# A change to a kernel

A Trainium2 kernel in raw Bass. Each change is traced through the code before it is run; then its result is given, and at the end why.

## The inputs

The reference program's inputs, by name, type and shape:

~~~text
x: float32 [64, 32, 256]
itok_B_1_198: int32 [64]
itok_B_0_7: int32 [64]
itok_B_0_6: int32 [64]
itok_B_0_15: int32 [64]
L0_cond_weights: float32 [200, 32, 32]
L0_attn_Wq: float32 [2048, 256]
L0_attn_Wk: float32 [2048, 256]
L0_attn_Wv: float32 [2048, 256]
L0_attn_Wg: float32 [2048, 256]
L0_attn_Wo: float32 [256, 2048]
L0_attn_Ws1: float32 [16, 256]
L0_attn_Ws2: float32 [1024, 16]
L0_attn_bs2: float32 [1024]
L0_attn_g_norm_weight: float32 [128]
L0_cond2_Wg: float32 [256, 1024]
L0_cond2_Wu: float32 [256, 1024]
L0_cond2_Wd: float32 [1024, 256]
L0_cond2_Ag: float32 [8, 256, 16]
L0_cond2_Bg: float32 [8, 16, 1024]
L0_cond2_Au: float32 [8, 256, 16]
L0_cond2_Bu: float32 [8, 16, 1024]
L0_cond2_Ad: float32 [8, 1024, 16]
L0_cond2_Bd: float32 [8, 16, 256]
L0_ffn_w1: float32 [682, 256]
L0_ffn_w3: float32 [682, 256]
L0_ffn_w2: float32 [256, 682]
L1_cond_W: float32 [256, 256]
L1_cond_A: float32 [8, 16, 256]
L1_cond_Bm: float32 [8, 256, 16]
L1_cond_scalings: float32 [8]
L1_attn_W_qkv: float32 [256, 768]
L1_attn_b_qkv: float32 [768]
L1_attn_W_dense: float32 [256, 256]
L1_attn_b_dense: float32 [256]
L1_cond2_W: float32 [16, 256, 256]
L1_cond2_b: float32 [16, 256]
L1_ffn_w_gate_up: float32 [1408, 256]
L1_ffn_w_down: float32 [256, 704]
~~~

## The kernel

This version passes the check below. Parts that the changes do not touch are left out, as marked.

~~~python
from contextlib import ExitStack
import concourse.bass as bass
from concourse import mybir
from concourse.bass import ds
F32 = mybir.dt.float32
F32R = mybir.dt.float32r
BF16 = mybir.dt.bfloat16
I32 = mybir.dt.int32
ALU = mybir.AluOpType
ACT = mybir.ActivationFunctionType
AX = mybir.AxisListType
P = 128
B, T, D = 64, 32, 256
BPG = P // T
# ... lines 15 to 17 left out
HQ = 4
NQ = H0 // HQ
QW = HQ * DK
SW = HQ * M0
RS = 16
RQ = 32
RW = 3 * RQ
STEPS = NQ * G
SLICE = KD * 4 * QW // G
RING = 2
PARTS = 4
LEAD = G + 1
CLAMP = 32.0
RMS_EPS = 1e-5
def attention0(nc, k, xres, x, cond, wcond, w_slices, wo, ws1, ws2b, ucol, gnorm, rope_cos, rope_sin, maskA, mask01):
    with ExitStack() as ctx:
        sb, psum, sem = k.tools(ctx)
        ident = k.ident
        TW = T * T
        WIDE = KD * 4 * QW
        PART = WIDE // PARTS
        QUAD = 4
        TOK = QUAD * P
        LAST = STEPS - 1
        hs_hi = sb("hs_hi", [P, KD, G * P], F32R)
        hs_lo = sb("hs_lo", [P, KD, G * P], F32R)
        uT = sb("uT", [RW, G * P], F32R)
        w_raw = sb("w_raw", [P, RING, SLICE])
        w_hi = sb("w_hi", [P, 2, WIDE], F32R)
        w_lo = sb("w_lo", [P, 2, WIDE], F32R)
        w_o = sb("w_o", [P, 2, HQ, D])
        w_s1 = sb("w_s1", [P, KD, RW])
        s1_hi = sb("s1_hi", [P, KD, RW], F32R)
# ... lines 51 to 58 stand in the diff
        u_col = sb("u_col", [RW, 1])
        turned = sb("turned", [P, 2, 2, 2, 2, TOK])
        flat = turned[:, :, :, :, :, :].rearrange("p b n a s t -> p (b n a s t)")
        bd = flat[:, 0:G * P].rearrange("p (g r) -> p g r", g=G)
        w_raw0 = [flat[:, 8 * TOK + j * PART:8 * TOK + (j + 1) * PART] for j in range(PARTS)]
        t1c, t1s, t2c, t2s = [sb(n, [P, TOK]) for n in ("t1c", "t1s", "t2c", "t2s")]
        v_s = sb("v_s", [P, 2, QW])
# ... lines 66 to 71 stand in the diff
        ok = sb("ok", [P, SW])
        ex = sb("ex", [P, SW])
        exz = sb("exz", [P, SW])
        mn = sb("mn", [P, HQ])
        sm = sb("sm", [P, HQ])
        sme = sb("sme", [P, HQ])
        pT_s = sb("pT_s", [P, SW])
        sq = sb("sq", [P, QW])
        ms = sb("ms", [P, HQ])
        mse = sb("mse", [P, HQ])
        mhalf = sb("mhalf", [P, HQ])
        rstd = sb("rstd", [P, HQ])
        og = sb("og", [P, QW])
        ogT_s = sb("ogT_s", [P, QW])
        PJ = [psum(f"PJ{i}", [P, QW]) for i in range(2)]
        TA = psum("TA", [P, QW])
        TB = psum("TB", [P, QW])
        AW = psum("AW", [P, QW])
        SC = psum("SC", [P, QW])
        OE = psum("OE", [P, QW])
        OO = psum("OO", [P, QW])
        chosen = v_s[0:B, :, :].rearrange("p s n -> p (s n)")
        s2_raw = [t2c[0:RW, :], t2s[0:RW, :]]
        products = [(t1c, t1s, t2c, t2s), (masked, og, sq, ogT_s)]
        scratch = nc.dram_tensor("chosen_rows", (B, TW), F32, kind="Internal").ap()
        def heads(ap, n=HQ):
            return ap.rearrange("p (h d) -> p h d", h=n)
        def pairs(ap):
            return ap.rearrange("p (a e d) -> p a e d", a=HQ // 2, e=2)
        def evens(bank):
            return bank[:, 0:2 * P].rearrange("p (a d) -> p a d", a=2)
        def twice(mask):
            return mask[:, :].unsqueeze(1).to_broadcast([P, 2, P])
        def turn_of(j):
            q = j // QUAD
            kind, pair = j % QUAD // 2, j % 2
            return q, q // QUAD % 2, kind, pair, slice(q % QUAD * TOK, (q % QUAD + 1) * TOK)
        def banks_of(j):
            return (PJ[0], PJ[1]) if j >= QUAD or j % 2 == 0 else (TA, TB)
        def products_of(j):
            return products[0 if j >= QUAD else j % 2]
        WO_AT = 4 + RING
        TURNS = QUAD * (STEPS // QUAD)
        ld = sem("ld")
        x_in = sem("x_in")
        idx_in, row_in, row_out, bd_zero, bd_in, wo_in = [sem(n) for n in "idx_in row_in row_out bd_zero bd_in wo_in".split()]
        u_high, s2_in, s2_first, s2_second = [sem(n) for n in "u_high s2_in s2_first s2_second".split()]
        w0_second, x_more = sem("w0_second"), sem("x_more")
        s1_in, s1_first, s1_second = [sem(n) for n in "s1_in s1_first s1_second".split()]
        hsT_mm, hs_first, hs_second = sem("hsT_mm"), sem("hs_first"), sem("hs_second")
        uT_mm = sem("uT_mm")
        uT_ev = sem("uT_ev")
        consts = sem("consts")
        wo_scaled = sem("wo_scaled")
        w0_in = [sem(f"w0_in{j}") for j in range(PARTS)]
        w_next = [sem("w_next_even"), sem("w_next_odd")]
        w_first, w_second = sem("w_first"), sem("w_second")
        x1_mm, x2_mm, v_mm, g_mm = sem("x1_mm"), sem("x2_mm"), sem("v_mm"), sem("g_mm")
        x1_cos, x1_sin, x2_cos, x2_sin, qk_add = [sem(n) for n in "x1_cos x1_sin x2_cos x2_sin qk_add".split()]
        s_mm, cum_mm = sem("s_mm"), sem("cum_mm")
        esT_tr, pT_tr, ogT_tr = [sem(n) for n in ("esT_tr", "pT_tr", "ogT_tr")]
# ... lines 133 to 138 stand in the diff
        w2_mm, w2_mask = sem("w2_mm"), sem("w2_mask")
        o_mm, o_sq, o_ms, o_eps, o_rstd, o_gate, o_norm = [
            sem(n) for n in ("o_mm", "o_sq", "o_ms", "o_eps", "o_rstd", "o_gate", "o_norm")]
        g_tanh, g_silu = sem("g_tanh"), sem("g_silu")
        y_mm, y_add = sem("y_mm"), sem("y_add")
        block = ctx.enter_context(nc.Block())
        LOADS = 6
        @block.sync
        def _(sp):
            sp.dma_start(idx_i[:, :], cond.unsqueeze(1)).then_inc(idx_in, 16)
            xg = x.rearrange("(g p) d -> p g d", p=P)
            sp.dma_start(w_s1[:, :, :], ws1).then_inc(s1_in, 16)
            for h in range(2):
                sp.dma_start(s2_raw[h], ws2b[:, h * QW:(h + 1) * QW]).then_inc(s2_in, 16)
            sp.dma_start(xres[:, 0:G // 2, :], xg[:, 0:G // 2, :]).then_inc(x_in, 16)
            sp.dma_start(xres[:, G // 2:G, :], xg[:, G // 2:G, :]).then_inc(x_more, 16)
            sp.wait_ge(row_in, 16)
            sp.dma_start(scratch, chosen).then_inc(row_out, 16)
            sp.wait_ge(row_out, 16)
            sp.wait_ge(bd_zero, 1)
            for b in range(BPG):
                blk = slice(b * T, (b + 1) * T)
                sp.dma_start(bd[blk, :, blk], scratch.rearrange("(g b) (a c) -> b a g c", b=BPG, a=T)[b]).then_inc(bd_in, 16)
            sp.dma_start(u_col[:, :], ucol).then_inc(ld, 16)
            for to, of in ((cosb, rope_cos), (sinb, rope_sin), (mA, maskA), (m01, mask01), (gn_col, gnorm)):
                sp.dma_start(to[:, :], of).then_inc(ld, 16)
            sp.dma_start(w_raw[:, G % RING, :], w_slices[G, :, :]).then_inc(w_next[G % RING], 16)
            sp.dma_start(w_o[:, :, :, :].rearrange("p s h d -> p (s h) d"), wo[:, 0:2 * HQ, :]).then_inc(wo_in, 16)
            for n in range(LEAD, STEPS):
                m = (n - WO_AT) // G
                if n % G == WO_AT % G and 2 <= m < NQ:
# ... lines 170 to 174 left out
        @block.gpsimd
        def _(pool):
            pool.memset(bd, 0.0).then_inc(bd_zero, 1)
            pool.wait_ge(idx_in, 16)
            pool.indirect_dma_start(chosen, None, wcond.rearrange("w a c -> w (a c)"),
                                    bass.IndirectOffsetOnAxis(ap=idx_i[:, 0:1], axis=0)).then_inc(row_in, 16)
            pool.memset(mhalf[:, :], -0.5).then_inc(consts, 1)
            pool.wait_ge(consts, 1)
            def split(n):
                slot, cols = n // G % 2, slice(n % G * SLICE, (n % G + 1) * SLICE)
                pool.wait_ge(w_first, n - G + PARTS + 1)
                pool.tensor_tensor(w_lo[:, slot, cols], w_raw[:, n % RING, :], w_hi[:, slot, cols].bitcast(F32),
                                   ALU.subtract).then_inc(w_second, 1)
            def rotate(j):
                q, _, kind, pair, _ = turn_of(j)
                to = turned[:, q % 2, kind, pair, :, :]
                if q >= 2:
                    pool.wait_ge(a_mm, QUAD * (q - 1))
                pool.wait_ge(x2_sin, j + 1)
                x1c, x1s, x2c, x2s = products_of(j)
                pool.tensor_tensor(to[:, 0, :], x1c[:, :], x2s[:, :], ALU.subtract)
                pool.tensor_tensor(to[:, 1, :], x2c[:, :], x1s[:, :], ALU.add).then_inc(qk_add, 1)
            def norm(i):
                pool.wait_ge(o_eps, i + 1)
                pool.tensor_tensor(rstd[:, :], mse[:, :], mhalf[:, :], ALU.pow).then_inc(o_rstd, 1)
                pool.wait_ge(o_rstd, i + 1)
                pool.wait_ge(o_gate, i + 1)
                pool.tensor_tensor(heads(og[:, :]), heads(og[:, :]),
                                   rstd[:, :].unsqueeze(2).to_broadcast([P, HQ, DK]), ALU.mult).then_inc(o_norm, 1)
            for j in range(PARTS // 2, PARTS):
                cols = slice(j * PART, (j + 1) * PART)
# ... lines 206 to 212 stand in the diff
            pool.wait_ge(wo_in, 16)
            def scale_out(m):
                w = w_o[:, m % 2, :, :]
                pool.tensor_scalar(w, w, gn_col[:, 0:1], 0.5, ALU.mult, ALU.mult).then_inc(wo_scaled, 1)
            scale_out(0)
            scale_out(1)
            for i in range(STEPS):
                if i >= 1:
                    norm(i - 1)
# ... lines 222 to 227 stand in the diff
                    split(LEAD + i)
                m = i // G + 1
                if i % G == 12 and 2 <= m < NQ:
                    pool.wait_ge(wo_in, 16 * m)
                    scale_out(m)
            norm(LAST)
        @block.tensor
        def _(pe):
            banks = (PJ[0], PJ[1], TA, TB, AW, SC, OE, OO)
            pe.wait_ge(x_in, 16)
            pe.wait_ge(bd_in, 16 * BPG)
            for g in range(G):
                if g == G // 2:
                    pe.wait_ge(x_more, 16)
                for c in range(KD):
                    m = pe.matmul(banks[g // 2][:, (g % 2 * KD + c) * P:(g % 2 * KD + c + 1) * P],
                                  xres[:, g, c * P:(c + 1) * P], bd[:, g, :], start=True, stop=True)
                if g % 2:
                    m.then_inc(hsT_mm, 1)
            def low_rank():
                pe.wait_ge(s1_second, 1)
                terms = [(c, w, h) for c in range(KD) for w, h in ((s1_hi, hs_hi), (s1_hi, hs_lo), (s1_lo, hs_hi))]
                for n, bank in enumerate((AW, SC, OE, OO)):
                    pe.wait_ge(hs_second, n + 5)
                    for j, (c, w, h) in enumerate(terms):
                        m = pe.matmul(bank[0:RW, :], w[:, c, :], h[:, c, n * 512:(n + 1) * 512],
                                      start=(j == 0), stop=(j == len(terms) - 1))
                    m.then_inc(uT_mm, 1)
            def quarter(j, half, done, part=slice(0, None)):
                _, slot, kind, pair, toks = turn_of(j)
                terms = [(c, w, h) for c in range(KD) for w, h in ((w_hi, hs_hi), (w_hi, hs_lo), (w_lo, hs_hi))]
                for n, (c, w, h) in list(enumerate(terms))[part]:
                    a = (kind * KD + c) * QW + (pair * 2 + half) * P
                    m = pe.matmul(banks_of(j)[half][:, :], w[:, slot, a:a + P], h[:, c, toks],
# ... lines 262 to 264 left out
            def project(i, kind, bank, done, part=slice(0, None)):
                slot, toks = i // G % 2, slice(i % G * P, (i % G + 1) * P)
                terms = [(c, h, w) for c in range(KD) for h, w in ((hs_hi, w_hi), (hs_lo, w_hi), (hs_hi, w_lo))]
                for n, (c, h, w) in list(enumerate(terms))[part]:
                    a = (kind * KD + c) * QW
                    m = pe.matmul(bank[:, :], h[:, c, toks], w[:, slot, a:a + QW], start=(n == 0), stop=(n == len(terms) - 1))
                if part.stop is None:
                    m.then_inc(done, 1)
            def x1(i):
                j = QUAD + i
                if j < TURNS:
                    pe.wait_ge(v_ev, i + 1)
                    if j >= G:
                        pe.wait_ge(w_second, j // G * G + 1 - G // 2)
                    quarter(j, 0, x1_mm)
            def x2(i, part):
                j = QUAD + i
                if j < TURNS:
                    if part.start == 0:
                        pe.wait_ge(g_silu, i + 1)
                    quarter(j, 1, x2_mm, part)
            def proj_v(i, part):
                if part.start == 0:
                    pe.wait_ge(x1_sin, min(QUAD + i, TURNS))
                    pe.wait_ge(v_ev, i)
                    pe.wait_ge(w_second, i // G * G + 1)
                project(i, 2, PJ[0], v_mm, part)
            def proj_g(i, part):
                if part.start == 0:
                    pe.wait_ge(x2_sin, min(QUAD + i, TURNS))
                    pe.wait_ge(g_silu, i)
                project(i, 3, PJ[1], g_mm, part)
            def slots(i):
                pe.wait_ge(z_rec, i * 2)
                n = i // G
# ... lines 300 to 307 stand in the diff
                m.then_inc(done, 1)
            def turn_es(i):
                pe.wait_ge(s_exp, i + 1)
                pe.wait_ge(ogT_ev, i - 1) if i >= 2 else None
                pe.wait_ge(qk_add, QUAD) if i == 0 else None
                turn(TB, es, SW // P, esT_tr)
            def scores(i):
                q, toks = i // QUAD, slice(i % QUAD * P, (i % QUAD + 1) * P)
                pe.wait_ge(qk_add, QUAD * (q + 1))
                pe.wait_ge(w2_mask, i)
                for a in range(2):
                    for s in range(2):
                        for e in range(2):
                            rows = slice(e * M0, (e + 1) * M0)
                            m = pe.matmul([AW, TA][e][:, a * P:(a + 1) * P], turned[rows, q % 2, 1, a, s, toks],
                                          turned[rows, q % 2, 0, a, s, toks], start=(s == 0), stop=(s == 1))
                m.then_inc(a_mm, 1)
            def slot_scores(i):
                pe.wait_ge(a_mask, i + 1)
                pe.wait_ge(ok_z, i)
                for h in range(HQ):
                    for b in range(BPG):
                        toks = slice(b * T, (b + 1) * T)
                        m = pe.matmul(OE[toks, h * M0:(h + 1) * M0], masked[toks, h * P + b * T:h * P + (b + 1) * T],
                                      es[toks, h * M0:(h + 1) * M0], start=True, stop=True, tile_position=(b * T, b * T))
                m.then_inc(ok_mm, 1)
            def turn_og(i):
                pe.wait_ge(esT_ev, min(i + 2, STEPS))
                pe.wait_ge(o_norm, i + 1)
                turn(TB, og, HQ, ogT_tr)
            def heads_out(i):
                pe.wait_ge(ogT_ev, i + 1)
# ... lines 340 to 345 left out
            def turn_p(i):
                pe.wait_ge(p_z, i + 1)
                turn(TA, exz, SW // P, pT_tr)
            def slot_weights(i):
                pe.wait_ge(pT_ev, i + 1)
                pe.wait_ge(esT_ev, i + 1)
                pe.wait_ge(y_add, i - 1) if i >= 2 else None
                for h in range(HQ):
                    rows, col = slice(h % 2 * M0, (h % 2 + 1) * M0), slice(h // 2 * P, (h // 2 + 1) * P)
                    m = pe.matmul([AW, TA][h % 2][:, col], esT_s[rows, col], pT_s[rows, col], start=True, stop=True)
                m.then_inc(w2_mm, 1)
            def values(i):
                pe.wait_ge(w2_mask, i + 1)
                pe.wait_ge(v_ev, i + 1)
                pe.wait_ge(o_gate, i)
                pe.wait_ge(o_sq, i)
                for h in range(HQ):
                    m = pe.matmul(OO[:, h * P:(h + 1) * P], masked[:, h * P:(h + 1) * P], v_s[:, i % 2, h * P:(h + 1) * P],
                                  start=True, stop=True)
                m.then_inc(o_mm, 1)
            A = slice(0, None)
            pe.wait_ge(w0_second, PARTS // 2)
            pe.wait_ge(hs_second, 4)
            for j in range(2):
                quarter(j, 0, x1_mm)
                quarter(j, 1, x2_mm)
            low_rank()
            for j in range(2, QUAD):
                pe.wait_ge(x1_sin, j - 1)
                quarter(j, 0, x1_mm)
                pe.wait_ge(x2_sin, j - 1)
                quarter(j, 1, x2_mm)
            pe.wait_ge(uT_ev, 4)
            pe.wait_ge(s2_second, 2)
            slots(0)
# ... lines 381 to 386 stand in the diff
                more = i < LAST
                if i >= 1:
                    values(i - 1)
                scores(i)
                x1(i)
                if more:
                    slots(i + 1)
                slot_scores(i)
                if i >= 2:
# ... lines 396 to 406 stand in the diff
                    turn_es(i + 1)
                    proj_g(i + 1, A)
            values(LAST)
            heads_out(LAST - 1)
            turn_og(LAST)
            heads_out(LAST)
        @block.scalar
        def _(act):
            def copy(out_, in_, ready, n, done):
                act.wait_ge(ready, n)
                act.activation(out_, in_, ACT.Copy).then_inc(done, 1)
            def v_out(i):
# ... lines 419 to 425 stand in the diff
            def g_t(i):
                act.wait_ge(g_mm, i + 1)
                act.wait_ge(o_gate, i - 1) if i >= 2 else None
                act.activation(gs[:, i % 2, :], PJ[1][:, :], ACT.Tanh, scale=0.5).then_inc(g_tanh, 1)
            def split(n):
                slot, cols = n // G % 2, slice(n % G * SLICE, (n % G + 1) * SLICE)
                act.wait_ge(w_next[n % RING], 16 * ((n - G) // RING + 1))
                act.activation(w_hi[:, slot, cols], w_raw[:, n % RING, :], ACT.Copy).then_inc(w_first, 1)
            for j in range(PARTS):
                part = slice(j * G // PARTS, (j + 1) * G // PARTS)
                act.dma_start(w_raw0[j].rearrange("p (g n) -> p g n", n=SLICE),
                              w_slices[part, :, :].rearrange("g p n -> p g n")).then_inc(w0_in[j], 16)
            act.wait_ge(s1_in, 16)
            act.activation(s1_hi[:, :, :], w_s1[:, :, :], ACT.Copy).then_inc(s1_first, 1)
            act.wait_ge(s2_in, 32)
            for h in range(2):
                act.activation(w_s2[:, h * QW:(h + 1) * QW], s2_raw[h], ACT.Copy).then_inc(s2_first, 1)
            def w_high(j):
                act.wait_ge(w0_in[j], 16)
                act.activation(w_hi[:, 0, j * PART:(j + 1) * PART], w_raw0[j], ACT.Copy).then_inc(w_first, 1)
            w_high(0)
            w_high(1)
            for n, bank in enumerate((PJ[0], PJ[1], TA, TB, AW, SC, OE, OO)):
                act.wait_ge(hsT_mm, n + 1)
                act.activation(hs_hi[:, :, 2 * n * P:(2 * n + 2) * P].rearrange("p c (g r) -> p g c r", g=2),
                               bank[:, :].rearrange("p (g c r) -> p g c r", g=2, c=KD), ACT.Copy).then_inc(hs_first, 1)
            w_high(2)
            w_high(3)
            act.wait_ge(ld, 16 * LOADS)
# ... lines 455 to 460 stand in the diff
            esT_out(0)
            split(G)
            def square(i):
                act.wait_ge(o_mm, i + 1)
                act.wait_ge(o_ms, i)
                act.activation(sq[:, :], OO[:, :], ACT.Square).then_inc(o_sq, 1)
            def ogT_out(i):
                act.wait_ge(y_mm, i)
                copy(ogT_s[:, :], TB[:, :], ogT_tr, i + 1, ogT_ev)
            for i in range(STEPS):
                more = i < LAST
                if i >= 1:
                    square(i - 1)
                if LEAD + i < STEPS:
                    split(LEAD + i)
                act.wait_ge(ok_min, i + 1)
                act.wait_ge(p_z, i)
                act.wait_ge(p_sum, i)
                for h in range(HQ):
                    cols = slice(h * M0, (h + 1) * M0)
                    act.activation(ex[:, cols], ok[:, cols], ACT.Exp, scale=-1.0, bias=mn[:, h:h + 1]).then_inc(ok_exp, 1)
                if more:
                    s_e(i + 1)
                act.wait_ge(w2_mm, i)
                copy(pT_s[:, :], TA[:, 0:SW], pT_tr, i + 1, pT_ev)
                if i >= 1:
                    ogT_out(i - 1)
                if more:
                    v_out(i + 1)
                    esT_out(i + 1)
                    g_t(i + 1)
            square(LAST)
            ogT_out(LAST)
        @block.vector
        def _(dve):
            dve.wait_ge(s1_first, 1)
            dve.tensor_tensor(s1_lo[:, :, :], w_s1[:, :, :], s1_hi[:, :, :].bitcast(F32), ALU.subtract).then_inc(s1_second, 1)
            low = slice(2 * RQ, RW)
            dve.wait_ge(s2_first, 2)
            for h in range(2):
                cols = slice(h * QW, (h + 1) * QW)
                dve.tensor_tensor(w_s2[low, cols], s2_raw[h][low, :], w_s2[low, cols].bitcast(F32), ALU.subtract).then_inc(s2_second, 1)
            for j in range(PARTS // 2):
                cols = slice(j * PART, (j + 1) * PART)
                dve.wait_ge(w_first, j + 1)
                dve.tensor_tensor(w_lo[:, 0, cols], w_raw0[j], w_hi[:, 0, cols].bitcast(F32), ALU.subtract).then_inc(w0_second, 1)
            for n, bank in enumerate((PJ[0], PJ[1], TA, TB, AW, SC, OE, OO)):
                dve.wait_ge(hs_first, n + 1)
                cols = slice(2 * n * P, (2 * n + 2) * P)
                dve.tensor_tensor(hs_lo[:, :, cols].rearrange("p c (g r) -> p g c r", g=2),
                                  bank[:, :].rearrange("p (g c r) -> p g c r", g=2, c=KD),
                                  hs_hi[:, :, cols].bitcast(F32).rearrange("p c (g r) -> p g c r", g=2),
# ... lines 513 to 531 stand in the diff
                dve.wait_ge(p_z, i)
                cols = slice(half * SW // 2, (half + 1) * SW // 2)
                dve.reciprocal(enz[:, cols], SC[:, SW:2 * SW][:, cols]).then_inc(z_rec, 1)
            def silu(i):
                dve.wait_ge(g_tanh, i + 1)
                dve.scalar_tensor_tensor(out=gs[:, i % 2, :], in0=gs[:, i % 2, :], scalar=1.0, in1=PJ[1][:, :],
                                         op0=ALU.add, op1=ALU.mult).then_inc(g_silu, 1)
            def y_out(i):
                dve.wait_ge(y_mm, i + 1)
                dve.tensor_tensor(xres[:, i % G, :], AW[:, 2 * P:2 * P + D], xres[:, i % G, :], ALU.add).then_inc(y_add, 1)
            def gated(i):
                dve.wait_ge(g_silu, i + 1)
                dve.wait_ge(o_sq, i + 1)
                dve.wait_ge(ogT_tr, i)
                dve.tensor_tensor(og[:, :], OO[:, :], gs[:, i % 2, :], ALU.mult).then_inc(o_gate, 1)
            def u_low(n):
                dve.wait_ge(u_high, n + 1)
                rows, cols = slice(RQ, RQ + RS), slice(n * 512, (n + 1) * 512)
                dve.tensor_tensor(uT[rows, cols], (AW, SC, OE, OO)[n][rows, :], uT[rows, cols].bitcast(F32),
                                  ALU.subtract).then_inc(uT_ev, 1)
            def norm_sum(i):
                dve.wait_ge(o_sq, i + 1)
                dve.tensor_reduce(ms[:, :], heads(sq[:, :]), AX.X, ALU.add).then_inc(o_ms, 1)
                dve.wait_ge(o_ms, i + 1)
                dve.wait_ge(p_eps, i + 1)
                dve.wait_ge(o_rstd, i)
                dve.scalar_tensor_tensor(out=mse[:, :], in0=ms[:, :], scalar=1.0 / DK, in1=sme[:, :],
                                         op0=ALU.mult, op1=ALU.add).then_inc(o_eps, 1)
            for j in range(QUAD):
                x1_by_cos(j)
                x1_by_sin(j)
                x2_by_both(j)
# ... lines 564 to 569 left out
            for i in range(STEPS):
                j, more = QUAD + i, i < LAST
# ... lines 572 to 584 left out
                dve.scalar_tensor_tensor(out=ok[:, :], in0=OE[:, 0:SW], scalar=-1.0, in1=enz[:, :],
# ... lines 586 to 588 left out
                if more:
# ... lines 590 to 602 left out
                if more:
# ... lines 604 to 606 left out
                for odd, bank in enumerate((AW, TA)):
                    m = dve.tensor_tensor(pairs(masked[:, :])[:, :, odd, :], evens(bank), twice(m01), ALU.mult)
                m.then_inc(w2_mask, 1)
            y_out(LAST - 1)
            gated(LAST)
            norm_sum(LAST)
            y_out(LAST)
def mlp0(nc, k, xres, raw, following, idx, wg, wu, wd, ag, au, ad, bg, bu, bd, w1, w3, w2):
# ... lines 615 to 625 left out
    with ExitStack() as ctx:
        sb, psum, sem = k.tools(ctx)
# ... lines 628 to 649 left out
        bank = [psum(f"m{i}", [P, W]) for i in range(8)]
# ... lines 651 to 676 left out
        def low(eng, n, done):
            eng.wait_ge(w_first, n + 1)
            for r, _, hi, lo in parts_of(n):
                m = eng.tensor_tensor(lo, r, hi.bitcast(F32), ALU.subtract)
            m.then_inc(done, 1)
        def high(act, n):
            act.wait_ge(w_in[n], 16 * len(pieces[n]))
            for r, _, hi, _ in parts_of(n):
                m = act.activation(hi, r, ACT.Copy)
# ... lines 686 to 704 left out
        def h_low(eng, n, m, s, first, second):
            eng.wait_ge(first, n)
            eng.tensor_tensor(hT[1][s, m % 2, :], h[s, m % 2, :], hT[0][s, m % 2, :].bitcast(F32),
                              ALU.subtract).then_inc(second, 1)
        @block.gpsimd
        def _(pool):
            pool.memset(ones[:, :], 1.0).then_inc(ones_set, 1)
            pool.memset(sums[:, :], 0.0).then_inc(ones_set, 1)
            def u_low(i):
                pool.wait_ge(u_first, i + 1)
                pool.tensor_tensor(ug_p[1][:, :], ugm[:, :], ug_p[0][:, :].bitcast(F32), ALU.subtract)
                pool.tensor_tensor(uu_p[1][:, :], uum[:, :], uu_p[0][:, :].bitcast(F32), ALU.subtract).then_inc(u_second, 1)
# ... lines 717 to 731 left out
        def _(pe):
            def product(out_, w, x, cols, start, stop):
                for j, (a, b) in enumerate(((0, 0), (1, 0), (0, 1))):
                    q = pe.matmul(out_, w[a][cols], x[b], start=start and j == 0, stop=stop and j == 2)
# ... lines 736 to 845 left out
        def _(act):
            def xT_out(i):
                act.wait_ge(xT_tr, i + 1)
                for c in range(KD):
                    m = act.activation(xT[0][:, c, :], bank[c][:, :], ACT.Copy)
                m.then_inc(xT_first, 1)
            def u_high(i):
                act.wait_ge(u_mask, i + 1)
                act.activation(ug_p[0][:, :], ugm[:, :], ACT.Copy)
                act.activation(uu_p[0][:, :], uum[:, :], ACT.Copy).then_inc(u_first, 1)
            def h_high(n, m, s, ready, first, used, start=None):
# ... lines 857 to 861 left out
                act.activation(hT[0][s, m % 2, :], h[s, m % 2, :], ACT.Copy).then_inc(first, 1)
            def step(i, nxt=True):
# ... lines 864 to 872 left out
                act.activation(adm_p[0][:, :], adm[:, :], ACT.Copy).then_inc(ad_first, 1)
# ... lines 874 to 876 left out
                for c in range(KD):
                    m = act.activation(zT[0][:, c, :], bank[4 + c][:, :], ACT.Copy, scale=0.5)
# ... lines 879 to 896 left out
        def _(dve):
            def spread(i):
                return hot[:, ds(i * BS, BS)].unsqueeze(2).to_broadcast([P, BS, T])
# ... lines 900 to 903 left out
            def xT_low(i):
                dve.wait_ge(xT_first, i + 1)
                for c in range(KD):
                    m = dve.tensor_tensor(xT[1][:, c, :], bank[c][:, :], xT[0][:, c, :].bitcast(F32), ALU.subtract)
# ... lines 908 to 929 left out
            def ternary(to, w, col, p=P):
# ... lines 931 to 933 left out
                return dve.tensor_tensor(to, to.bitcast(F32), w, ALU.subtract)
# ... lines 935 to 958 left out
            def step(i, nxt=True, far=True):
# ... lines 960 to 976 left out
                dve.tensor_tensor(adm_p[1][:, :], adm[:, :], adm_p[0][:, :].bitcast(F32), ALU.subtract).then_inc(ad_second, 1)
# ... lines 978 to 980 left out
                for c in range(KD):
                    m = dve.scalar_tensor_tensor(out=zT[1][:, c, :], in0=bank[4 + c][:, :], scalar=0.5,
                                                 in1=zT[0][:, c, :].bitcast(F32), op0=ALU.mult, op1=ALU.subtract)
# ... lines 984 to 1029 left out
def attention1(nc, k, xres, here, last):
    idx_i, wc_s, aa_s, bm_s, scal_s, wqkv_s, bqkv_s, wden_s, bden_s, cneg_s, rcos_s, rsin_s = here
    HD, NH = 16, 16
    with ExitStack() as ctx:
        sb, psum, sem = k.tools(ctx)
# ... lines 1035 to 1049 left out
        (following_in, b_add, idx_cast, hot_set, x_copy, xT_tr, xT_ev, a_mm, a_mask, c_mm, cT_ev, qk_mm, v_mm, qk_add,
         v_add, r_cos, r_sin, r_sum, qT_tr, kT_tr, qT_ev, kT_ev, s_mm, s_cut, s_max, s_sub, s_exp, s_sum, s_rec, e_tr,
         o_mm, o_nrm, oT_tr, oT_ev, y_mm, y_add, pads) = [sem("a1_" + n) for n in (
            "following_in b_add idx_cast hot_set x_copy xT_tr xT_ev a_mm a_mask c_mm cT_ev qk_mm v_mm qk_add "
            "v_add r_cos r_sin r_sum qT_tr kT_tr qT_ev kT_ev s_mm s_cut s_max s_sub s_exp s_sum s_rec e_tr "
# ... lines 1055 to 1075 left out
        def _(pool):
            pool.memset(qk[:, :, :], 0.0).then_inc(pads, 1)
            def front(g):
# ... lines 1079 to 1081 left out
                cos = rcos_s[:, :].unsqueeze(1).to_broadcast([P, 2 * NH, 4])
                sin = rsin_s[:, :].rearrange("p (s d) -> p s d", s=2).unsqueeze(1).to_broadcast([P, 2 * NH, 2, 2])
# ... lines 1084 to 1101 left out
            pool.tensor_copy(last.hot_t[:, :, :], last.hot[:, :].unsqueeze(2).to_broadcast([last.BR, B, T])).then_inc(e_hot, 1)
# ... lines 1103 to 1105 left out
            pool.tensor_tensor(last.be_s[low, :], last.be_raw[low, :], last.be_s[low, :].bitcast(F32), ALU.subtract).then_inc(e_bias, 1)
# ... lines 1107 to 1220 left out
        def _(act):
            def x_out(g):
                act.activation(x_st[:, :], xres[:, ds(g, 1), :].rearrange("p a d -> p (a d)"), ACT.Copy).then_inc(x_copy, 1)
            def xT_out(g):
                act.wait_ge(xT_tr, g + 1)
                act.activation(xT[:, :, :].rearrange("p c r -> p (c r)"), A[:, 0:D], ACT.Copy).then_inc(xT_ev, 1)
            def c_out(g):
                act.wait_ge(c_mm, g + 1)
                act.activation(cT[:, :, :].rearrange("p c r -> p (c r)"), A[:, 0:D], ACT.Copy).then_inc(cT_ev, 1)
            def qk_out(g):
                for t_, bank, tr, ev in ((qT, QK, qT_tr, qT_ev), (kT, KT, kT_tr, kT_ev)):
                    act.wait_ge(tr, g + 1)
                    act.wait_ge(s_mm, g)
                    act.activation(t_[:, :, :].rearrange("p c r -> p (c r)"), bank[:, :], ACT.Copy).then_inc(ev, 1)
            def soft(g):
                act.wait_ge(s_sub, g + 1)
                act.activation(ex[:, :, :], sh[:, :, :], ACT.Exp, scale=HD ** -0.5).then_inc(s_exp, 1)
            def oT_out(g):
                act.wait_ge(oT_tr, g + 1)
                act.activation(oT[:, :, :].rearrange("p c r -> p (c r)"), O[:, 0:D], ACT.Copy).then_inc(oT_ev, 1)
# ... lines 1241 to 1266 left out
        def _(dve):
# ... lines 1268 to 1274 left out
            def choose(g):
                dve.wait_ge(a_mm, g + 1)
                dve.tensor_tensor(am_[:, :].rearrange("p (b t) -> p b t", t=T), A[:, 0:P].rearrange("p (b t) -> p b t", t=T),
                                  hot[:, ds(g * BPG, BPG)].unsqueeze(2).to_broadcast([P, BPG, T]), ALU.mult).then_inc(a_mask, 1)
# ... lines 1279 to 1284 left out
            def cut(g):
                dve.wait_ge(s_mm, g + 1)
                dve.tensor_tensor(s[:, :, :].rearrange("p (r a) j -> p r a j", r=4),
                                  S[:, :, 0:4 * T].rearrange("p r (a j) -> p r a j", a=4),
                                  cneg_s[:, :].unsqueeze(1).unsqueeze(1).to_broadcast([P, 4, 4, T]), ALU.add).then_inc(s_cut, 1)
            def soft(g):
# ... lines 1291 to 1293 left out
                dve.tensor_tensor(sh[:, :, :], s[:, :, :], mx[:, :].unsqueeze(2).to_broadcast([P, NH, T]),
                                  ALU.subtract).then_inc(s_sub, 1)
            def turn_e(g):
                dve.wait_ge(s_exp, g + 1)
# ... lines 1298 to 1302 left out
            def o_out(g):
                dve.wait_ge(o_mm, g + 1)
                dve.wait_ge(s_rec, g + 1)
                dve.tensor_tensor(heads(o[:, :]), heads(O[:, 0:D]), rs[:, :].unsqueeze(2).to_broadcast([P, NH, HD]),
# ... lines 1307 to 1377 left out
def mlp1(nc, k, xres, out, last):
# ... lines 1379 to 1383 left out
    with ExitStack() as ctx:
        sb, psum, sem = k.tools(ctx)
# ... lines 1386 to 1546 left out
        def _(act):
            def xT_out(g):
# ... lines 1549 to 1551 left out
                act.activation(xT[:, g % 2, :, :].rearrange("p c r -> p (c r)"), XY[:, 0:D], ACT.Copy).then_inc(xT_ev, 1)
            def yT_out(g):
                act.wait_ge(y_tr, g + 1)
                act.activation(yqT[:, g % 2, :, :].rearrange("p c r -> p (c r)"), XY[:, D:2 * D], ACT.Copy,
# ... lines 1556 to 1561 left out
            def hT_out(g):
                act.wait_ge(h_tr, g + 1)
                act.activation(hqT[:, g % 2, :, :].rearrange("p c r -> p (c r)"), HT[:, 0:HC * P], ACT.Copy,
                               bias=-RND).then_inc(hT_ev, 1)
            def w1_high(c):
                for n, (a, b) in enumerate(BANKS):
                    act.wait_ge(w_tr, c * NB + n + 1)
                    for x, y, f in parts(a, b):
                        m = act.activation(w1_hi[:, c, x:y], turned(c, x, y), ACT.Copy, scale=f)
# ... lines 1571 to 1578 left out
            act.activation(w2qT[:, 0:HC - 1, 0:P], GU[:, 0:(HC - 1) * P].rearrange("p (m c) -> p m c", c=P), ACT.Copy, bias=-RND)
            act.activation(w2qT[0:hw[-1], HC - 1, 0:P], GU[0:hw[-1], (HC - 1) * P:HC * P], ACT.Copy, bias=-RND).then_inc(w2_first, 1)
# ... lines 1581 to 1591 left out
        def _(dve):
            def w1_low(c):
                for n, (a, b) in enumerate(BANKS):
                    dve.wait_ge(w_hi, c * NB + n + 1)
                    for x, y, f in parts(a, b):
                        m = dve.scalar_tensor_tensor(out=w1_lo[:, c, x:y], in0=turned(c, x, y), scalar=f,
                                                     in1=w1_hi[:, c, x:y].bitcast(F32), op0=ALU.mult, op1=ALU.subtract)
# ... lines 1599 to 1666 left out
            def sb(name, shape, dt=F32):
                return ctx.enter_context(nc.sbuf_tensor(name, shape, dt))
            def psum(name, shape, dt=F32):
                return ctx.enter_context(nc.psum_tensor(name, shape, dt))
            def sem(name):
                made.append(nc.alloc_semaphore(name=name))
                return made[-1]
# ... lines 1674 to 1680 left out
        sb, _, sem = tools(whole)
# ... lines 1682 to 1706 left out
def layout(i):
    import numpy as np
# ... lines 1709 to 1712 left out
    by_half = np.arange(QW).reshape(HQ // 2, 2, 2, DK // 2).transpose(0, 2, 1, 3).ravel()
    w = np.stack([rows(i["L0_attn_W" + c].T).reshape(P, KD, NQ, QW)[..., by_half if c in "qk" else slice(None)] for c in "qkvg"], 3)
    slices = w.transpose(2, 0, 3, 1, 4).reshape(NQ, P, G, SLICE).transpose(0, 2, 1, 3).reshape(STEPS, P, SLICE)
    s1, s2 = np.zeros((D, RW), np.float32), np.zeros((RW, H0 * M0), np.float32)
# ... lines 1717 to 1719 left out
        if n != 1:
            s2[n * RQ + RS] = i["L0_attn_bs2"]
    NH1 = 16
    by_part = np.arange(3 * D).reshape(NH1, 3, D // NH1).transpose(1, 0, 2).ravel()
    return {
        "x": i["x"].reshape(B * T, D), "cond": i["itok_B_1_198"], "wcond": i["L0_cond_weights"],
        "w_slices": slices,
        "wo": rows(i["L0_attn_Wo"].T), "ws1": rows(s1),
        "ws2b": s2,
        "gnorm": i["L0_attn_g_norm_weight"].reshape(DK, 1),
        "ada0": i["itok_B_0_7"],
        "wg": rows(i["L0_cond2_Wg"]), "wu": rows(i["L0_cond2_Wu"]), "wd": rows(i["L0_cond2_Wd"]),
        "ag": ranks(i["L0_cond2_Ag"]), "au": ranks(i["L0_cond2_Au"]), "ad": ranks(i["L0_cond2_Ad"]),
        "bg": i["L0_cond2_Bg"].reshape(P, -1), "bu": i["L0_cond2_Bu"].reshape(P, -1), "bd": i["L0_cond2_Bd"].reshape(P, -1),
        "w1": rows(i["L0_ffn_w1"].T), "w3": rows(i["L0_ffn_w3"].T), "w2": i["L0_ffn_w2"].T,
        "ada1": i["itok_B_0_6"],
        "wc": rows(i["L1_cond_W"].T), "aa": rows(i["L1_cond_A"].reshape(P, D).T),
        "bm": i["L1_cond_Bm"].transpose(0, 2, 1).reshape(P, D), "scal": np.repeat(i["L1_cond_scalings"], 16).reshape(P, 1),
        "wqkv1": rows(i["L1_attn_W_qkv"][:, by_part]), "bqkv1": i["L1_attn_b_qkv"][by_part],
        "wden": rows(i["L1_attn_W_dense"]), "bden": i["L1_attn_b_dense"],
        "expert": i["itok_B_0_15"],
        "we": i["L1_cond2_W"].reshape(-1, KD, P, D).transpose(0, 2, 1, 3), "be": np.concatenate([i["L1_cond2_b"]] * 3),
        "w1i": i["L1_ffn_w_gate_up"], "w2i": i["L1_ffn_w_down"],
    }
def constants():
    import numpy as np
    def rotary(width):
        inv = 1.0 / np.float32(10000.0) ** (np.arange(0, width, 2, dtype=np.float32) / width)
        angle = np.arange(T, dtype=np.float32)[:, None] * inv[None].astype(np.float32)
        c, s = np.cos(angle), np.sin(angle)
        return np.tile(np.concatenate([c, c], 1), (BPG, 1)), np.tile(np.concatenate([-s, s], 1), (BPG, 1))
# ... lines 1751 to 1757 stand in the diff
        "identity": np.eye(P, dtype=np.float32), "ucol": (np.arange(RW) % (2 * RQ) == RS).astype(np.float32).reshape(RW, 1),
        "slot": np.where(np.arange(3 * 16) // 16 == 1, -1, np.arange(3 * 16) % 16).astype(np.float32).reshape(3 * 16, 1),
        "pcol": (np.arange(P) // 16).astype(np.float32).reshape(P, 1), "prow": np.arange(P, dtype=np.float32).reshape(P, 1),
        "rope_cos": np.cos(turn0), "rope_sin": np.sin(turn0),
        "mask_scale": seen * np.float32(DK ** -0.5), "mask01": seen,
        "cneg": np.tile(later, (BPG, 1)), "rcos1": cos1, "rsin1": sin1,
    }
def kernel(**inputs):
    import numpy as np
    import concourse.bacc as bacc
    from concourse.bass_utils import run_bass_kernel_spmd
    nc = bacc.Bacc("TRN2", target_bir_lowering=False, num_devices=1)
    arrays, aps = {}, {}
    for name, a in {**layout({n: np.asarray(v) for n, v in inputs.items()}), **constants()}.items():
        a = np.ascontiguousarray(a)
        arrays[f"in_{name}"] = a
        aps[name] = nc.dram_tensor(f"in_{name}", a.shape, mybir.dt.from_np(a.dtype), kind="ExternalInput").ap()
    out = nc.dram_tensor("out_rows", (B * T, D), F32, kind="ExternalOutput").ap()
    build(nc, aps, out)
    r = run_bass_kernel_spmd(nc, [arrays], core_ids=[0])
    return r.results[0]["out_rows"].reshape(B, T, D)
~~~

## The check

Each version is built for the chip and then run in the instruction-level simulator with its race detector on. The run must end, and the outputs must be finite and agree with the reference within bounds. A version can fail by a data race, a semaphore race, a deadlock, NaN or inf, wrong values, a read of memory that it has not written, or a refusal by the build. The simulator fills memory that was never written with NaN and refuses most reads of bytes that still belong to an earlier tile.

## Change 1, to the kernel above

~~~diff
--- before.py
+++ after.py
@@ -51,8 +51,8 @@
         s1_lo = sb("s1_lo", [P, KD, RW], F32R)
         w_s2 = sb("w_s2", [RW, H0 * M0], F32R)
         gn_col = sb("gn_col", [P, 1])
-        cosb = sb("cosb", [P, TOK])
-        sinb = sb("sinb", [P, TOK])
+        cosb = sb("cosb", [P, T])
+        sinb = sb("sinb", [P, T])
         mA = sb("mA", [P, P])
         m01 = sb("m01", [P, P])
         idx_i = sb("idx_i", [B, 1], I32)
@@ -66,6 +66,9 @@
         gs = sb("gs", [P, 2, QW])
         sclip = sb("sclip", [P, SW])
         es = sb("es", [P, SW])
+        m01_r = sb("m01_r", [P, P], F32R)
+        es_hi = sb("es_hi", [P, SW], F32R)
+        es_lo = sb("es_lo", [P, SW], F32R)
         enz = sb("enz", [P, SW])
         esT_s = sb("esT_s", [P, SW])
         masked = sb("masked", [P, QW])
@@ -133,6 +136,7 @@
         esT_ev, pT_ev, ogT_ev = [sem(n) for n in ("esT_ev", "pT_ev", "ogT_ev")]
         v_ev = sem("v_ev")
         s_clip, s_exp, z_rec = sem("s_clip"), sem("s_exp"), sem("z_rec")
+        s_first, s_second, m01_in = sem("s_first"), sem("s_second"), sem("m01_in")
         a_mm, a_mask = sem("a_mm"), sem("a_mask")
         ok_mm, ok_z, ok_min, ok_exp = [sem(n) for n in ("ok_mm", "ok_z", "ok_min", "ok_exp")]
         p_sum, p_eps, p_z = sem("p_sum"), sem("p_eps"), sem("p_z")
@@ -206,7 +210,13 @@
                 pool.wait_ge(w_first, j + 1)
                 m = pool.tensor_tensor(w_lo[:, 0, cols], w_raw0[j], w_hi[:, 0, cols].bitcast(F32), ALU.subtract)
             m.then_inc(w_second, 1)
+            def slots_low(i):
+                pool.wait_ge(s_first, i + 1)
+                pool.wait_ge(cum_mm, i)
+                pool.tensor_tensor(es_lo[:, :], es[:, :], es_hi[:, :].bitcast(F32), ALU.subtract).then_inc(s_second, 1)
             for j in range(QUAD):
+                if j == QUAD - 1:
+                    slots_low(0)
                 rotate(j)
             split(G)
             pool.wait_ge(ld, 16 * LOADS)
@@ -222,6 +232,8 @@
                 pool.wait_ge(ok_exp, HQ * (i + 1))
                 pool.wait_ge(pT_tr, i)
                 pool.tensor_tensor(exz[:, :], ex[:, :], enz[:, :], ALU.mult).then_inc(p_z, 1)
+                if i < LAST:
+                    slots_low(i + 1)
                 if QUAD + i < TURNS:
                     rotate(QUAD + i)
                 if LEAD + i < STEPS:
@@ -300,8 +312,9 @@
                 pe.matmul(SC[:, 0:SW], uT[:, i % G * P:(i % G + 1) * P], w_s2[:, n * SW:(n + 1) * SW],
                           start=True, stop=True).then_inc(s_mm, 1)
             def running(i):
-                pe.wait_ge(s_exp, i + 1)
-                pe.matmul(SC[:, SW:2 * SW], m01[:, :], es[:, :], start=True, stop=True).then_inc(cum_mm, 1)
+                pe.wait_ge(s_second, i + 1)
+                pe.matmul(SC[:, SW:2 * SW], m01_r[:, :], es_hi[:, :], start=True, stop=False)
+                pe.matmul(SC[:, SW:2 * SW], m01_r[:, :], es_lo[:, :], start=False, stop=True).then_inc(cum_mm, 1)
             def turn(bank, src, n, done):
                 for h in range(n):
                     m = pe.transpose(bank[:, h * P:(h + 1) * P], src[:, h * P:(h + 1) * P], ident[:, :])
@@ -381,6 +394,7 @@
             proj_v(0, A)
             proj_g(0, A)
             pe.wait_ge(ld, 16 * LOADS)
+            pe.wait_ge(m01_in, 1)
             running(0)
             turn_es(0)
             for i in range(STEPS):
@@ -396,11 +410,10 @@
                     heads_out(i - 2)
                 x2(i, A)
                 turn_p(i)
-                if more:
-                    running(i + 1)
                 if i >= 1:
                     turn_og(i - 1)
                 if more:
+                    running(i + 1)
                     proj_v(i + 1, A)
                 slot_weights(i)
                 if more:
@@ -419,7 +432,10 @@
                 copy(v_s[:, i % 2, :], PJ[0][:, :], v_mm, i + 1, v_ev)
             def s_e(i):
                 act.wait_ge(s_clip, i + 1)
+                act.wait_ge(s_second, i)
                 act.activation(es[:, :], sclip[:, :], ACT.Exp).then_inc(s_exp, 1)
+                act.wait_ge(cum_mm, i)
+                act.activation(es_hi[:, :], sclip[:, :], ACT.Exp).then_inc(s_first, 1)
             def esT_out(i):
                 act.wait_ge(w2_mm, i)
                 copy(esT_s[:, :], TB[:, 0:SW], esT_tr, i + 1, esT_ev)
@@ -455,6 +471,7 @@
             for n, bank in enumerate((AW, SC, OE, OO)):
                 act.wait_ge(uT_mm, n + 1)
                 act.activation(uT[:, n * 512:(n + 1) * 512], bank[0:RW, :], ACT.Identity, bias=u_col[:, 0:1]).then_inc(u_high, 1)
+            act.activation(m01_r[:, :], m01[:, :], ACT.Copy).then_inc(m01_in, 1)
             s_e(0)
             v_out(0)
             g_t(0)
@@ -513,19 +530,23 @@
                                   ALU.subtract).then_inc(hs_second, 1)
             dve.wait_ge(ld, 16 * LOADS)
             dve.wait_ge(s2_second, 2)
+            def turned_by(out_, bank, table):
+                by = "p (b t) -> p b t"
+                return dve.tensor_tensor(out_.rearrange(by, t=T), bank[:, :].rearrange(by, t=T),
+                                         table[:, :].unsqueeze(1).to_broadcast([P, TOK // T, T]), ALU.mult)
             def x1_by_cos(j):
                 dve.wait_ge(x1_mm, j + 1)
                 dve.wait_ge(qk_add, j if j >= QUAD else max(j - 1, 0))
-                dve.tensor_tensor(products_of(j)[0][:, :], banks_of(j)[0][:, :], cosb[:, :], ALU.mult).then_inc(x1_cos, 1)
+                turned_by(products_of(j)[0][:, :], banks_of(j)[0], cosb).then_inc(x1_cos, 1)
             def x1_by_sin(j):
-                dve.tensor_tensor(products_of(j)[1][:, :], banks_of(j)[0][:, :], sinb[:, :], ALU.mult).then_inc(x1_sin, 1)
+                turned_by(products_of(j)[1][:, :], banks_of(j)[0], sinb).then_inc(x1_sin, 1)
             def x2_by_both(j):
                 dve.wait_ge(x2_mm, j + 1)
-                dve.tensor_tensor(products_of(j)[2][:, :], banks_of(j)[1][:, :], cosb[:, :], ALU.mult).then_inc(x2_cos, 1)
-                dve.tensor_tensor(products_of(j)[3][:, :], banks_of(j)[1][:, :], sinb[:, :], ALU.mult).then_inc(x2_sin, 1)
+                turned_by(products_of(j)[2][:, :], banks_of(j)[1], cosb).then_inc(x2_cos, 1)
+                turned_by(products_of(j)[3][:, :], banks_of(j)[1], sinb).then_inc(x2_sin, 1)
             def clip(i):
                 dve.wait_ge(s_mm, i + 1)
-                dve.wait_ge(s_exp, i)
+                dve.wait_ge(s_first, i)
                 dve.tensor_scalar(sclip[:, :], SC[:, 0:SW], CLAMP, -CLAMP, ALU.min, ALU.max).then_inc(s_clip, 1)
             def z(i, half):
                 dve.wait_ge(cum_mm, i + 1)
@@ -1751,7 +1772,7 @@
     j, t = np.arange(P)[:, None], np.arange(P)[None]
     seen = ((j // T == t // T) & (j <= t)).astype(np.float32)
     inv0 = 1.0 / np.float32(10000.0) ** (np.arange(0, DK, 2, dtype=np.float32) / DK)
-    turn0 = np.tile((np.arange(T, dtype=np.float32)[:, None] * inv0[None].astype(np.float32)).T, (2, QW // T))
+    turn0 = np.tile((np.arange(T, dtype=np.float32)[:, None] * inv0[None].astype(np.float32)).T, (2, 1))
     cos1, sin1 = rotary(4)
     later = np.where(np.arange(T)[None] > np.arange(T)[:, None], np.float32(-1e30), np.float32(0))
     return {
~~~

### Trace

1. Hunks in order.
 - `cosb`/`sinb` shrink from `[P, TOK]` to `[P, T]`.
 - New SBUF `m01_r`, `es_hi`, `es_lo` (F32R).
 - New semaphores `s_first`, `s_second`, `m01_in`.
 - Pool gains `slots_low`, called with 0 before `rotate(3)` and with i+1 after the `exz` product of trip i.
 - `running` becomes two F32R matmuls into `SC[:, SW:2*SW]`, gated by `s_second`.
 - PE gains a wait on `m01_in` before `running(0)`.
 - `running(i + 1)` moves behind `turn_og(i - 1)`.
 - `s_e` gains two waits and a second Exp into `es_hi`.
 - ACT writes `m01_r`.
 - The DVE rotation products read the table through a broadcast, and `clip` waits on `s_first` instead of `s_exp`.
 - The host table `turn0` is tiled `(2, 1)`.

2. Shapes. `turn(TB, es, SW // P, ...)` and `esT_s[rows, col]`, with two columns of P for four heads, give SW = 256 and M0 = 64. `QW` fills a 512-word bank, so DK = 128. `inv0` has 64 entries, and `(T x 64).T` is 64 x 32. Tiling by `(2, 1)` gives 128 x 32, which matches `[P, T]` in the DMA `sp.dma_start(to[:, :], of)`. The old table repeated those 32 columns 16 times. Do the values agree? In `turned_by`, column b*32+t of the bank meets `table[:, t]`, with shape [128, 16, 32] on all three operands (TOK // T = 16). The old column b*32+t held the same number. One input is PSUM and the other SBUF, so the rule of at most one PSUM tensor on VectorE holds.

3. Space. The tables free 2 * 480 * 4 = 3840 bytes per partition. The new tiles take 512 + 1024 + 1024 = 2560. SBUF use falls.

4. Operand kinds. `m01_r` is written by an ACT Copy into F32R, as `s1_hi` is; `es_hi` by an Exp into F32R; `es_lo` by a Pool subtract into F32R, as `w_lo` is. Pool touches only SBUF here. Both matmul operands are F32R, 128 x 128 against 128 x 256, within one bank. Is precision lost? `m01_r` holds 0 and 1, which survive rounding. `es_hi` is the rounded Exp of the same `sclip` that gave `es`, so hi + lo rebuilds `es` closely. The values stay finite, since the clamp is 32.

5. PSUM accumulation in SC. The first matmul has `start=True` and the second `start=False`, back to back on PE with nothing between. The Trainium skill's PSUM page says a starting matmul clears the written bits of the whole bank on its quadrants. `slots` uses SC's other half, but as a closed single matmul, so no open sum is cleared. The second matmul finds its columns' bits set by the first and adds.

6. First reads. `m01_r`: ACT writes it after `act.wait_ge(ld, 16 * LOADS)`, and `m01` is among the six loads; PE waits `m01_in` 1 before `running(0)`. `es`, `es_hi`: `slots_low(0)` waits `s_first` 1, raised by the second Exp. Is the first Exp finished by then? ScalarE is a strict FIFO, and `s_first` is attached to the later engine instruction, so completion of the second follows that of the first. `es_lo`: PE waits `s_second` 1.

7. Overwrites of `es`. `s_e(i+1)` runs in ACT trip i after `ok_min` ≥ i+1. The printed DVE op forms `ok` from OE, so `slot_scores(i)` precedes it (the exact wait is in left-out lines). `turn_es(i)` sits earlier on PE, where matmuls complete in program order. The new Pool reader, `slots_low(i)`, is covered by `act.wait_ge(s_second, i)` inside `s_e`, which for i+1 asks for i+1. For i = 0 that is `s_second` ≥ 1, after `slots_low(0)`.

8. Overwrites of `es_hi` and `es_lo`. Before `es_hi` for index 1, ACT waits `cum_mm` ≥ 1, meaning both matmuls of `running(0)`, and `s_second` ≥ 1 covers the Pool read. Before `es_lo` for index 1, Pool waits `cum_mm` ≥ 1. For index LAST the same counts stand at LAST. `sclip` is read twice now; `clip(i)` waits `s_first` ≥ i, which covers both Exps of i-1.

9. SC bank collisions. `running(i+1)` writes SC while DVE could read it in `clip(i+1)` or `z(i, half)`. `s_second` i+2 needs `s_first` i+2, which needs `s_clip` i+2, so the clip is done. `slots(i+1)`, earlier on PE, waits `z_rec` ≥ 2(i+1), so both halves of `z(i)` are done. After it, `z(i+1)` waits `cum_mm` i+2, raised only by the second matmul. `slots(i+2)` writes after `z_rec` 2(i+2).

10. Startup deadlock? Pool stops at `slots_low(0)` before `rotate(3)`, with `qk_add` at 3. It needs `s_e(0)`, hence `clip(0)`, hence `slots(0)`. PE reaches `slots(0)` after quarters 2 and 3, which wait `x1_sin`/`x2_sin` up to 2, and `uT_ev` 4. DVE's j = 3 products wait `max(j - 1, 0)` = 2, satisfied by `rotate(0)` and `rotate(1)`. So nothing printed before `clip(0)` needs `rotate(3)`; its call is in left-out lines. The first printed waits for `qk_add` 4 are x1_by_cos(4), `turn_es(0)` and `scores(0)`. `turn_es(0)` follows `running(0)`, which needs only `slots_low(0)`. Delaying `rotate(3)` also keeps `masked`, `og`, `sq` and `ogT_s` live longer. `scores(0)` waits `qk_add` 4, so their later writers, which follow it, come afterwards.

11. Loop deadlock? Trip i = 5: Pool does norm(4), exz(5), `slots_low(6)`, then `rotate(9)` and a split. `slots_low(6)` needs `s_first` 7, from ACT's `s_e(6)`, which follows the four Exps of trip 5 and needs `s_clip` 7, `s_second` 6, `cum_mm` 6. The last two belong to trip 4. `clip(6)` needs `s_mm` 7 from `slots(6)`, issued on PE before `slot_scores(5)`, plus `s_first` 6. DVE's x1_by_cos(9) waits `qk_add` 9, meaning `rotate(8)`, in Pool trip 4 behind `slots_low(5)`, which needs only `clip(5)` of the prior trip.

12. The moved `running(6)` now stands behind `turn_og(4)`, which waits `o_norm` 5 and `esT_ev` 6. Could that close a cycle with a DVE wait on `cum_mm`? `turn_p(5)`, before both, waits `p_z` 6; Pool raises that only after norm(4), so `o_norm` 5 was already implied. `esT_ev` 6 comes from `esT_out(5)` in ACT trip 4. `slot_weights(5)` stood behind `running(6)` before too, so DVE's `clip(6)` already had to precede `w2_mask`. No cycle appears. On the last trip `more` is false, and Pool's `if i < LAST` matches: STEPS calls of `slots_low`, `s_e` and `running` each.

13. Weighing. Every new read has a writer ordered ahead of it, and every rewrite waits for all its readers. The riskiest access is ACT's rewrite of `es` and `es_hi` against Pool and PE; `act.wait_ge(s_second, i)` with `act.wait_ge(cum_mm, i)` closes it. What remains is the unseen DVE order around `clip`, where a hang would be the failure. The forecast is a pass.

Verdict before the run: it passes the check (chance of passing: 87 in 100).

### Result

The version passed the check. It also gave the right result on a Trainium2 chip.

## Why change 1 passed

A near version deadlocked:

~~~text
DeadlockException: Deadlock detected!
simulate(): machine quiescent with 13 timeline(s) still parked — deadlock:
  Core 0: PL waits for ACT, ACT waits for PE, PE waits for PL.
  The program has branches, so an instruction said to be still to come may never run.
  Core 0: PL is stuck at I-216 (TensorTensor, kernel.py:190): w_first (Sem131) is 4 and must be >= 5. ACT I-7766 (Activation, kernel.py:448) would add 1, but comes 1 instruction after I-7764, where ACT is stuck; 47 more instructions would add to it.
[cut]
~~~

From that version to this one:

~~~diff
--- before.py
+++ after.py
@@ -211,5 +211,11 @@
                 m = pool.tensor_tensor(w_lo[:, 0, cols], w_raw0[j], w_hi[:, 0, cols].bitcast(F32), ALU.subtract)
             m.then_inc(w_second, 1)
+            def slots_low(i):
+                pool.wait_ge(s_first, i + 1)
+                pool.wait_ge(cum_mm, i)
+                pool.tensor_tensor(es_lo[:, :], es[:, :], es_hi[:, :].bitcast(F32), ALU.subtract).then_inc(s_second, 1)
             for j in range(QUAD):
+                if j == QUAD - 1:
+                    slots_low(0)
                 rotate(j)
             split(G)
@@ -219,9 +225,4 @@
                 w = w_o[:, m % 2, :, :]
                 pool.tensor_scalar(w, w, gn_col[:, 0:1], 0.5, ALU.mult, ALU.mult).then_inc(wo_scaled, 1)
-            def slots_low(i):
-                pool.wait_ge(s_first, i + 1)
-                pool.wait_ge(cum_mm, i)
-                pool.tensor_tensor(es_lo[:, :], es[:, :], es_hi[:, :].bitcast(F32), ALU.subtract).then_inc(s_second, 1)
-            slots_low(0)
             scale_out(0)
             scale_out(1)
~~~

The place most easily broken is where `slots_low(0)` stands in the Pool queue. Pool's `split(G)` waits `w_first` ≥ `n - G + PARTS + 1` = 5. The four `w_high` calls give 4, and the fifth comes from ACT's `split(G)`, which stands behind `esT_out(0)`. That copy waits `esT_tr` 1 from `turn_es(0)`, which PE issues after `running(0)`, and `running(0)` now waits `s_second` 1 from `slots_low(0)`.

The near version put `slots_low(0)` behind Pool's `split(G)`, which closes the ring. The message shows it: Pool is stuck with `w_first` at 4, needing 5, with "PL waits for ACT, ACT waits for PE, PE waits for PL". ACT's I-7764 is likely the `esT_out(0)` copy; the cut text does not name it.

Here `if j == QUAD - 1: slots_low(0)` precedes `split(G)`. It needs `s_e(0)`, which ACT issues ahead of `esT_out(0)`. `turn_es(0)` also waits `qk_add` 4, and `rotate(3)` too stands ahead of `split(G)`. In the kernel before the change, `running` waited only `s_exp`, so PE did not need Pool there.

The deciding rule comes from code and message: an instruction behind a parked wait on an in-order queue cannot release that wait.

The trace in hindsight. The forecast was right. Step 10 decided it, but only in part: it cleared `rotate(3)` and PE's startup waits, and never followed ACT's `esT_out(0)` to `split(G)`, nor Pool's `split(G)` wait for `w_first` 5, which is the ring that the near version met. Step 11 is false where `slots_low(5)` "needs only `clip(5)`": it waits `s_first` 6 and `cum_mm` 5, so `running(4)` too. Step 6 read strict FIFO on ScalarE as completion order. Step 13 is false where the `s_second` and `cum_mm` waits close the rewrite of `es` against PE: PE reads `es` in `turn_es(i)` and `slot_scores(i)`, which come after `running(i)`, and the `cum_mm` wait stands behind the Exp into `es`; the `ok_min` wait of step 7 covers those reads. Steps 7, 10 and 13 leaned on left-out lines for `ok_min` and the `clip` order; the pass settles the doubt about a hang there in the simulator, and the chip run gave the right result.

To carry over. When a change makes one engine wait on a new step of another, follow from the new instruction's place in its queue every wait ahead of it, and check that none of them is met only by work behind the new wait.
